# A change to a kernel

A Trainium2 kernel in raw Bass for eight cores. Each change is traced through the code before it is run; then its result is given, and at the end why.

## The inputs

From the reference program:

~~~python
kernel_name = 'mk_adaln_d1_jaxref_2048_7e5292'
~~~

The reference program's inputs, by name, type and shape, before any split over the cores:

~~~text
L0_attn_x: float32 [8, 2048, 2048]
L0_attn_Wq: float32 [2048, 2048]
L0_attn_Wk: float32 [2048, 512]
L0_attn_Wv: float32 [2048, 512]
L0_attn_Wo: float32 [2048, 2048]
L0_ffn_gate_w: float32 [2048, 6144]
L0_ffn_up_w: float32 [2048, 6144]
L0_ffn_down_w: float32 [6144, 2048]
L0_ffn_gate_scale: float32 [6144]
L0_ffn_up_scale: float32 [6144]
L0_ffn_down_scale: float32 [2048]
L0_c: float32 [8, 2048]
L0_wmod: float32 [2048, 12288]
~~~

## The kernel

This version passes the check below. Parts that the changes do not touch are left out, as marked.

~~~python
import math
from contextlib import ExitStack
import numpy as np
import concourse.bass as bass
import concourse.mybir as mybir
from concourse.bass_utils import run_bass_kernel_spmd
F32 = mybir.dt.float32
BF16 = mybir.dt.bfloat16
F8 = mybir.dt.float8e4
AF = mybir.ActivationFunctionType
ALU = mybir.AluOpType
AX = mybir.AxisListType
D = 2048
T = 2048
NK = 16
H, HK, HD = 16, 4, 128
I = 6144
NM = 48
EPS = 1e-5
QSCALE = 1.0 / math.sqrt(HD)
BIG = 1e30
SA, CA, GA_, SB, CB, GB_ = range(6)
_CACHE = {}
MODS = [(v, s) for s in range(4) for v in (SB, CB)]
MOD_STEP = [0, 1, 2, 3, 4, 5, 7, 8]
WB_SEQ = [["wv"] + [("m",) + MODS[i] for i in range(6)] + ["wq2"]
          + [("m", GA_, s) for s in range(4)],
          ["wk", "wq1"] + [("m",) + MODS[i] for i in (6, 7)] + ["wq3"]]
def attention_plan():
    plan = [[] for _ in range(262)]
    def put(tiles, first, slots):
        n = 16 * len(tiles)
        for i in range(n):
            sl = plan[first + i * slots // n]
            tile, kc = tiles[i // 16], i % 16
            if sl and sl[-1][0] == tile:
                sl[-1][2] = kc + 1
            else:
                sl.append([tile, kc, kc + 1])
    for j in range(15):
        tiles = [("q", j + 1, r) for r in range(4)]
        if j in MOD_STEP:
            tiles.append(("m",) + MODS[MOD_STEP.index(j)])
        if j >= 11:
            tiles.insert(4 if j < 14 else 3, ("m", GA_, j - 11))
        put(tiles, 16 * j, 16)
    put([("row", s) for s in range(4)] + [("wo", t) for t in range(4)], 240, 20)
    return plan
PLAN = attention_plan()
HEAD = ([("v", tc) for tc in range(8)]
        + [("k", b, kh) for b in range(2) for kh in range(4)]
        + [t for b in (2, 3) for t in [("v", 4 * b + i) for i in range(4)]
           + [("k", b, kh) for kh in range(4)]])
SA_BEHIND = {("k", 1, 1): 0, ("k", 1, 3): 1, ("v", 9): 2, ("v", 11): 3,
             ("k", 2, 1): 4, ("k", 2, 3): 5, ("v", 13): 6, ("v", 15): 7}
ROOTS = {("v", 1): (4,), ("v", 2): (5,), ("v", 3): (6, 7), ("k", 0, 0): (8,),
         ("k", 0, 1): (9,), ("k", 0, 2): (10,), ("k", 0, 3): (11,), ("v", 9): (12,), ("v", 10): (13,),
         ("v", 11): (14,), ("k", 2, 0): (15,)}
def dense_order():
    order = [("m", CA, s) for s in range(4)]
    for tile in HEAD:
        order.append(tile)
        if tile in SA_BEHIND:
            order.append(("sa", SA_BEHIND[tile]))
    order += [("b", 1), ("b", 0)] + [("q", 0, r) for r in range(4)]
    for sl in PLAN:
        order += [tile for tile, lo, hi in sl if hi == 16]
    order += [("wo", t) for t in range(4, 64)]
    return order
ORDER = dense_order()
IDX = {key: i for i, key in enumerate(ORDER)}
LN1 = [(b, dc) for b in range(4) for dc in range(16)]
LN2_WO = {w0 + i: (16 * b + 2 * i, 16 * b + 2 * i + 2)
          for b, w0 in enumerate((19, 35, 51)) for i in range(8)}
LN2_FF = {2 + i: (48 + 2 * i, 50 + 2 * i) for i in range(8)}
FF_ACC = {52 + 10 * s + i: (s, i) for s in range(4) for i in range(4)}
FF_MOD = {56: 0, 66: 1, 76: 2, 86: 3}
DN_LAG = [6 * tc // 8 for tc in range(8)]
NSL = 262
def pos(b):
    return (b + 2) % 4
def key_blocks(qc):
    return min(qc + 1, 5)
def build():
    nc = bass.Bass("TRN2", target_bir_lowering=False)
    stack = ExitStack()
    def dram(name, shape, dtype, kind):
        return nc.dram_tensor(name, shape, dtype, kind=kind).ap()
    xin = dram("x", [T, D], F32, "ExternalInput")
    wq = dram("wq", [D, H * HD], F32, "ExternalInput")
    wk = dram("wk", [D, HK * HD], F32, "ExternalInput")
    wv = dram("wv", [D, HK * HD], F32, "ExternalInput")
    wo = dram("wo", [H * HD, D], F32, "ExternalInput")
    wmod = dram("wmod", [D, 6 * D], F32, "ExternalInput")
# ... lines 95 to 105 left out
    BASE, LIMIT = 16640, 229344
    def sb(name, shape, dtype, off):
        size = int(np.prod(shape[1:])) * mybir.dt.size(dtype)
        assert off % 32 == 0 and off + size <= LIMIT, (name, off, size)
        return nc.alloc_sbuf_tensor_at(name, shape, dtype, offset=off)
    O_S = BASE
    id_bf = sb("id_bf", [128, 128], BF16, O_S)
# ... lines 113 to 131 left out
    O_C = O_S + 4608
# ... lines 133 to 135 left out
    O_H = O_C + 4096
    h = sb("h", [128, 4, 16, 512], BF16, O_H)
    wos = sb("wos", [128, 4, 16, 512], BF16, O_H)
    fuse = sb("fuse", [128, NM, 1024], BF16, O_H)
    O_A = O_H + 65536
    at = sb("at", [128, 4, 16, 512], BF16, O_A)
    O_K = O_A + 65536
    k_fm = [sb("k_fm%d" % g, [128, T], BF16, off) for g, off in
            enumerate((O_A + 45056, O_A + 61440, O_K + 4096, O_K + 12288))]
    v_two = [sb("v_two0", [128, 2, 8192], BF16, O_A + 12288),
             sb("v_two1", [128, 2, 4096], BF16, O_K)]
    gu8 = sb("gu8", [128, 2, 2, 16, 512], F8, O_A + 32768)
    ga_b = sb("ga_b", [128, D], F32, O_K)
    gb_b = sb("gb_b", [128, D], F32, O_K)
    ds_b = sb("ds_b", [128, 4, 512], F32, O_K + 8192)
    yx = sb("yx", [128, 2, 512], F32, O_K + 8192)
    yt = sb("yt", [128, 2, 512], F32, O_K + 12288)
    O_B = O_K + 16384
    wb = sb("wb", [128, 2, 16, 512], BF16, O_B)
    x1c = [sb("x1c%d" % i, [128, D], F32, off) for i, off in
           enumerate((O_B + 16384, O_B + 24576, O_K + 8192))]
    ws = sb("ws", [128, 16, 512], BF16, O_B + 16384)
    O_Q = O_B + 32768
    q_fm = sb("q_fm", [128, 2, 4, 512], BF16, O_Q)
    s_p = sb("s_p", [128, 3, 640], BF16, O_Q + 8192)
    s_pt = sb("s_pt", [128, 2, 5, 4, 128], BF16, O_Q + 12032)
    h2st = sb("h2st", [128, 3, 512], BF16, O_Q + 16384)
    sy = sb("sy", [128, 2, 512], BF16, O_Q + 19456)
    h2b = [sb("h2b0", [128, 16, 512], BF16, O_B),
           sb("h2b1", [128, 16, 512], BF16, O_Q)]
    wa = [sb("wa%d" % i, [128, 16, 512], BF16, off) for i, off in
          enumerate((O_Q, O_H + 16384, O_H + 32768, O_K))]
    sah = sb("sah", [128, 2, 16, 256], BF16, O_Q)
    xs = [sb("xs%d" % i, [128, D], F32, off) for i, off in
          enumerate((O_A + 4096, O_A + 20480, O_H + 49152, O_H + 57344))]
    wq0 = [sb("wq0%d" % i, [128, 8, 512], BF16, O_A + 16384 * i + 4096)
           for i in range(2)]
    xh_at = [O_A + 16384 * (2 + i // 3) + 4096 * (i % 3) for i in range(6)]
    xh_at += [O_A, O_A + 16384]
    xh1 = [sb("xh1%d" % i, [128, D], BF16, xh_at[i]) for i in range(8)]
    xh2 = [sb("xh2%d" % b, [128, 4, D], BF16, off) for b, off in
           enumerate((O_Q, O_A + 32768, O_A + 49152, O_A))]
    d8 = [sb("d8%d" % i, [128, 8, 512], F8, O_B + 16384 + 4096 * i)
          for i in range(4)]
    d8.append(sb("d84", [128, 8, 512], F8, O_C))
    d8 += [sb("d8%d" % i, [128, 8, 512], F8, O_A + 49152 + 4096 * (i - 5))
           for i in range(5, 8)]
    PSf = nc.alloc_psum_tensor("PSf", [128, 4096], F32)
    def bank(i, w=512):
        return PSf[:, 512 * i:512 * i + w]
    def sem(name):
        return stack.enter_context(nc.semaphore(name))
    d_c = sem("d_c")
    d_k = sem("d_k")
    d_m = sem("d_m")
    d_x = [sem("d_x%d" % i) for i in range(4)]
    d_wa = [sem("d_wa%d" % i) for i in range(4)]
    d_sah = [sem("d_sah%d" % i) for i in range(2)]
    d_wq0 = sem("d_wq0")
    d_wb = [sem("d_wb%d" % i) for i in range(2)]
    d_wo = [sem("d_wo%d" % i) for i in range(4)]
    d_ws = sem("d_ws")
    d_xr = [sem("d_xr%d" % i) for i in range(3)]
# ... lines 199 to 210 left out
    ln_sd = sem("ln_sd")
    ln_rs = sem("ln_rs")
    ln_xh = sem("ln_xh")
    ln_mm = sem("ln_mm")
    ln_ea = sem("ln_ea")
    ln_ed = sem("ln_ed")
    l2_mm = sem("l2_mm")
    l2_ev = sem("l2_ev")
    sa_bf = sem("sa_bf")
    hs_d = sem("hs_d")
    kb_d = sem("kb_d")
    kb_p = sem("kb_p")
    dt_mm = sem("dt_mm")
    dt_fr = [sem("dt_fr%d" % i) for i in range(2)]
    at_qk = sem("at_qk")
    at_mx = sem("at_mx")
    at_ex = sem("at_ex")
    at_nm = sem("at_nm")
    at_tr = sem("at_tr")
    at_te = sem("at_te")
    at_av = sem("at_av")
    at_ae = sem("at_ae")
    wo_x1 = sem("wo_x1")
    ga_di = sem("ga_di")
    one_ok = sem("one_ok")
# ... lines 236 to 246 left out
    def slab(w, c0, n=512):
        return w[:, c0:c0 + n].rearrange("(c p) n -> p c n", p=128)
    def done(*tile):
        return IDX[tile] + 1
    def freed(e, *tile):
        t = IDX[tile]
        e.wait_ge(dt_fr[t % 2], t // 2 + 1)
    def landed(*what):
        key = what[0] if len(what) == 1 else what
        for slot in range(2):
            if key in WB_SEQ[slot]:
                return slot, 16 * (WB_SEQ[slot].index(key) + 1)
    def x1_landed(e):
        e.wait_ge(d_x1[0], 96)
        e.wait_ge(d_x1[1], 80)
        e.wait_ge(d_x1[2], 80)
    def sync_program(e):
        e.dma_start(cvec[:, :], c_p).then_inc(d_c, 16)
        e.dma_start(gsus[:, :], gu_p).then_inc(d_c, 16)
        for n in range(16):
            if n == 4:
                e.wait_ge(d_wb[0], 16)
            if n >= 4:
                e.wait_ge(ln_xh, n - 3)
            e.dma_start(xs[n % 4][:, :],
                        xin[n * 128:(n + 1) * 128, :]).then_inc(d_x[n % 4], 16)
        def load_x(tc):
            e.dma_start(x1c[tc % 3][:, :], xin[tc * 128:(tc + 1) * 128, :]
                        ).then_inc(d_xr[tc % 3], 16)
        def store_h2(i):
            e.wait_ge(l2_ev, i + 1)
            i -= 32
            e.dma_start(h2s[:, i // 16, i % 16, :],
                        h2st[:, i % 3, :]).then_inc(d_hs[i % 3], 16)
        e.wait_ge(dt_mm, done("q", 15, 3))
        load_x(0)
        load_x(1)
# ... lines 284 to 314 left out
            def load_yx(t):
                g = 32 * f + t
                s, tok = t // 8, f * 1024 + t % 8 * 128
                if g >= 2:
                    e.wait_ge(dn_y, g - 1)
                e.dma_start(yx[:, g % 2, :],
                            x1s[tok:tok + 128, s * 512:(s + 1) * 512]
                            ).then_inc(d_yx[g % 2], 16)
# ... lines 323 to 334 left out
    def gpsimd_program(e):
        e.dma_start(id_bf[:, :], ident).then_inc(d_k, 16)
        e.dma_start(s_mask[:, :, :], mask).then_inc(d_m, 16)
        def load_ca(s):
            e.dma_start(wa[s][:, :, :], slab(wmod, CA * D + s * 512)
                        ).then_inc(d_wa[s], 16)
        def load_sa(i):
            if i < 2:
                e.wait_ge(dt_mm, done("m", CA, 0))
            else:
                e.wait_ge(dt_mm, done("sa", i - 2))
            e.dma_start(sah[:, i % 2, :, :], slab(wmod, SA * D + i * 256, 256)
                        ).then_inc(d_sah[i % 2], 16)
        def load_wb(slot, w, c0):
            e.dma_start(wb[:, slot, :, :], slab(w, c0)).then_inc(d_wb[slot], 16)
        def load_mod(v, s):
            load_wb(landed("m", v, s)[0], wmod, v * D + s * 512)
        for s in range(4):
            load_ca(s)
        load_wb(0, wv, 0)
        e.wait_ge(d_x[3], 32)
        load_wb(1, wk, 0)
        for i in range(8):
            load_sa(i)
        e.wait_ge(ln_xh, 16)
        for i in range(2):
            e.dma_start(wq0[i][:, :, :], wq[1024 * i:1024 * (i + 1), 0:512]
                        .rearrange("(c p) n -> p c n", p=128)).then_inc(d_wq0, 16)
        e.wait_ge(dt_mm, done("b", 1))
        load_wb(1, wq, 512)
        e.wait_ge(dt_mm, done("b", 0))
        load_mod(*MODS[0])
        freed(e, "b", 1)
# ... lines 368 to 370 left out
        for i in range(1, 3):
            e.wait_ge(dt_mm, done("m", *MODS[i - 1]))
            load_mod(*MODS[i])
        for i in range(3, 6):
            e.wait_ge(dt_mm, done("m", *MODS[i - 1]))
            load_mod(*MODS[i])
        e.wait_ge(dt_mm, done("m", *MODS[5]))
        load_wb(0, wq, 1024)
        e.wait_ge(dt_mm, done("q", 7, 3))
        load_mod(*MODS[6])
        e.wait_ge(dt_mm, done("m", *MODS[6]))
        load_mod(*MODS[7])
        e.wait_ge(dt_mm, done("m", *MODS[7]))
        load_wb(1, wq, 1536)
        e.wait_ge(dt_mm, done("q", 11, 3))
        load_mod(GA_, 0)
        for s in range(4):
            if s < 3:
                e.wait_ge(dt_mm, done("m", GA_, s))
                load_mod(GA_, s + 1)
            e.wait_ge(dt_mm, done("q", 12 + s, 3))
            e.dma_start(wos[:, s, :, :], slab(wo, s * 512)).then_inc(d_wo[s], 16)
        def load_gu(n):
            p = n % 12
            e.dma_start(gu8[:, n % 2, 0, :, :], slab(gw, p * 512)).then_inc(
                d_gu[n % 2], 16)
            e.dma_start(gu8[:, n % 2, 1, :, :], slab(uw, p * 512)).then_inc(
                d_gu[n % 2], 16)
        def load_d8(n):
            s, pc = n % 24 // 6, n % 6
            o = n - 8
            if o >= 0:
                if o % 6 == 5:
                    e.wait_ge(dn_mm, 8 * (o // 6 + 1))
                else:
                    e.wait_ge(dn_pc, 5 * (o // 6) + o % 6 + 1)
            e.dma_start(d8[n % 8][:, :, :],
                        dw[pc * 1024:(pc + 1) * 1024, s * 512:(s + 1) * 512]
                        .rearrange("(c p) n -> p c n", p=128)).then_inc(
                            d_d8[n % 8], 16)
        def load_gb(s):
            e.dma_start(ws[:, :, :], slab(wmod, GB_ * D + s * 512)).then_inc(d_ws, 16)
# ... lines 413 to 432 left out
        e.wait_ge(dn_mm, 32)
        load_gu(13)
        for p in range(14, 24):
            e.wait_ge(gu_mm, 8 * (p - 1))
            load_gu(p)
        for n in range(24, 48):
            if n == 29:
                e.wait_ge(gu_mm, 192)
            load_d8(n)
    def tensor_program(e):
        def four(dst, chunks, dc):
            for c in range(4):
                mm = e.transpose(dst.bitcast(BF16)[:, c * 128:(c + 1) * 128],
                                 chunks[c][:, dc * 128:(dc + 1) * 128], id_bf[:, :])
            return mm
        def ln1_tile(L):
            b, dc = LN1[L]
            if dc == 0:
                e.wait_ge(ln_xh, 4 * (b + 1))
            if L >= 4:
                e.wait_ge(ln_ea if L % 2 == 0 else ln_ed, L // 2 - 1)
            k = b % 2 * 4
            four(bank(L % 4), xh1[k:k + 4], dc).then_inc(ln_mm, 1)
        def ln2_tile(i, base):
            b, dc = i // 16, i % 16
            if dc == 0:
                e.wait_ge(ln_xh, 20 + 4 * b)
            if i >= 4:
                e.wait_ge(l2_ev, i - 3)
            four(bank(base + i % 4), [xh2[b][:, c, :] for c in range(4)], dc
                 ).then_inc(l2_mm, 1)
        def columns(out, w, vec, n, lo=0, hi=16):
            for i in range(lo * n, hi * n):
                j, kc = i // 16, i % 16
                mm = e.matmul(out[:, j:j + 1], w[:, kc, j * 128:(j + 1) * 128],
                              vec[:, kc:kc + 1], start=(kc == 0), stop=(kc == 15))
            return mm
        def dense(tile, lo=0, hi=16):
            t = IDX[tile]
            out = bank(6 + t % 2)
            if lo == 0 and t >= 2:
                e.wait_ge(dt_fr[t % 2], t // 2)
            if tile[0] == "m" and tile[1] == CA:
                s = tile[2]
                e.wait_ge(d_wa[s], 16)
                mm = columns(out, wa[s], csilb, 4)
            elif tile[0] == "row":
                q = tile[1]
                if lo == 0:
                    e.wait_ge(one_ok, 1)
                    e.wait_ge(ga_di, q + 1)
                for kc in range(lo // 4, hi // 4):
                    mm = e.matmul(out[:, kc * 128:(kc + 1) * 128], ones[:, :],
                                  gdi[:, q % 2, kc, :], start=(kc == 0),
                                  stop=(kc == 3), skip_group_check=True)
            elif tile[0] == "m":
                slot, count = landed(*tile)
                if lo == 0:
                    e.wait_ge(d_wb[slot], count)
                mm = columns(out, wb[:, slot], csilb, 4, lo, hi)
            elif tile[0] == "sa":
                i = tile[1]
                e.wait_ge(d_sah[i % 2], 16 * (i // 2 + 1))
                mm = columns(out, sah[:, i % 2], csilb, 2)
            elif tile[0] == "b":
                mm = columns(out, wb[:, tile[1]], sab, 4)
            elif tile[0] == "v":
                tc = tile[1]
                if tc == 0:
                    e.wait_ge(d_wb[0], 16)
                if tc % 4 == 0:
                    e.wait_ge(ln_ea, 8 * (tc // 4 + 1))
                    e.wait_ge(ln_ed, 8 * (tc // 4 + 1))
                for kc in range(16):
                    mm = e.matmul(out, h[:, tc // 4, kc,
                                         tc % 4 * 128:(tc % 4 + 1) * 128],
                                  wb[:, 0, kc, :],
                                  start=(kc == 0), stop=(kc == 15))
            elif tile[0] == "k":
                tt, kh = tile[1:]
                if tile == ("k", 0, 0):
                    e.wait_ge(d_wb[1], 16)
                for kc in range(16):
                    mm = e.matmul(out, wb[:, 1, kc, kh * 128:(kh + 1) * 128],
                                  h[:, tt, kc, :],
                                  start=(kc == 0), stop=(kc == 15))
            elif tile[0] == "q":
                j, r = tile[1:]
                g, tt = j // 4, j % 4
                if lo == 0 and r == 0:
                    if j == 0:
                        e.wait_ge(d_wq0, 32)
                    if g == 0:
                        e.wait_ge(hs_d, 16 * (tt + 1))
                    elif tt == 0:
                        slot, count = landed("wq%d" % g)
                        e.wait_ge(d_wb[slot], count)
                for kc in range(lo, hi):
                    w = wq0[kc // 8][:, kc % 8, :] if g == 0 else wb[:, g % 2, kc, :]
                    mm = e.matmul(out, w[:, r * 128:(r + 1) * 128], h[:, tt, kc, :],
                                  start=(kc == 0), stop=(kc == 15))
            else:
                tc, s = tile[1] // 4, tile[1] % 4
                if lo == 0 and tc == 0:
                    e.wait_ge(d_wo[s], 16)
                if lo == 0 and s == 0:
                    e.wait_ge(at_ae, 49 + tc)
                for kc in range(lo, hi):
                    mm = e.matmul(out, at[:, pos(tc // 4), kc,
                                          tc % 4 * 128:(tc % 4 + 1) * 128],
                                  wos[:, s, kc, :],
                                  start=(kc == 0), stop=(kc == 15))
            if hi == 16:
                mm.then_inc(dt_mm, 1)
        e.wait_ge(d_k, 16)
        e.wait_ge(c_bf, 1)
        for s in range(4):
            dense(("m", CA, s))
            for L in range(4 * s, 4 * s + 4):
                ln1_tile(L)
        for tile in HEAD:
            dense(tile)
            if tile in SA_BEHIND:
                dense(("sa", SA_BEHIND[tile]))
            if tile == ("v", 3):
                for L in range(16, 32):
                    ln1_tile(L)
            if tile[0] == "k" and 1 <= tile[1] < 3 and tile[2] >= 2:
                for L in range(8 * tile[2] - 16, 8 * tile[2] - 8):
                    ln1_tile(16 * (tile[1] + 1) + L)
        e.wait_ge(sa_bf, 1)
        for i in (1, 0):
            dense(("b", i))
        for r in range(4):
            dense(("q", 0, r))
        for m in range(NSL):
            todo = PLAN[m]
            if m < 256:
                j, r = m // 16, m % 4
                g, qc = j // 4, m // 4 % 16
                if m % 16 < 4:
                    q = IDX["q", j, r]
                    e.wait_ge(dt_fr[q % 2], q // 2 + 1)
                if m == 0:
                    e.wait_ge(kb_d, 1)
                    e.wait_ge(d_m, 16)
                    e.wait_ge(ln_ea, 32)
                    e.wait_ge(ln_ed, 32)
                elif m % 64 == 0:
                    e.wait_ge(kb_p, g)
                if m >= 2:
                    e.wait_ge(at_ex, m - 1)
                nb = key_blocks(qc)
                c0 = qc - nb + 1
                o = m % 2 * 1024
                ql = q_fm[:, j % 2, r, qc % 4 * 128:(qc % 4 + 1) * 128]
                n = min(nb, 4)
# ... lines 590 to 604 left out
            if 2 <= m < 258:
# ... lines 606 to 610 left out
                for b in range(nb):
                    mm = e.transpose(
                        bank(4).bitcast(BF16)[:, b * 128:(b + 1) * 128],
                        s_p[:, it % 3, b * 128:(b + 1) * 128], id_bf[:, :])
                mm.then_inc(at_tr, 1)
            for part in todo[1:]:
                dense(*part)
            if m >= 6 and (m - 6) % 4 == 0 and m - 6 < 256:
# ... lines 619 to 625 left out
                for b in range(nb):
                    mm = e.matmul(
                        bank(5), v_two[g // 2][:, g % 2, (c0 + b) * 128:
                                          (c0 + b + 1) * 128],
                        s_pt[:, k % 2, b, :, :].rearrange("p a b -> p (a b)"),
                        start=(b == 0), stop=(b == nb - 1))
                mm.then_inc(at_av, 1)
        for w in range(4, 64):
            dense(("wo", w))
# ... lines 635 to 637 left out
        for f in range(2):
            for u in range(96):
# ... lines 640 to 651 left out
                for kc in range(16):
                    mm = e.matmul(bank(g % 2 * 2),
                                  gu8[:, p % 2, 0, kc, mi * 128:(mi + 1) * 128],
                                  h2b[tt][:, kc, :],
                                  start=(kc == 0), stop=(kc == 15))
                mm.then_inc(gg_mm, 1)
                if g >= 2:
                    e.wait_ge(gu_fu, g - 1)
                for kc in range(16):
                    mm = e.matmul(bank(g % 2 * 2 + 1),
                                  gu8[:, p % 2, 1, kc, mi * 128:(mi + 1) * 128],
                                  h2b[tt][:, kc, :],
                                  start=(kc == 0), stop=(kc == 15))
                mm.then_inc(gu_mm, 1)
                if f == 0 and u in LN2_FF:
                    for i in range(*LN2_FF[u]):
                        if i < 52:
                            e.wait_ge(dt_fr[0], (len(ORDER) + 1) // 2)
                            e.wait_ge(dt_fr[1], len(ORDER) // 2)
                        ln2_tile(i, 4)
                if f == 0 and u in FF_MOD:
# ... lines 673 to 678 left out
            for rnd in range(24 + DN_LAG[7]):
                for tc in range(8):
# ... lines 681 to 693 left out
                    for mi in range(8):
                        m = pc * 8 + mi
                        mm = e.matmul(bank(tc),
                                      fuse[:, m, tc * 128:(tc + 1) * 128],
                                      d8[g % 8][:, mi, :],
                                      start=(m == 0), stop=(m == NM - 1))
                    if pc == 5:
                        mm.then_inc(dn_mm, 1)
                    elif tc == 7:
                        mm.then_inc(dn_pc, 1)
    def vector_program(e):
        own = [0]
        def mark(ins):
            own[0] += 1
            ins.then_inc(dv, 1)
        def settle():
            e.wait_ge(dv, own[0])
        def spread(n):
            settle()
            mark(e.bn_aggr(mv[:, n, :], bn[:, n % 2, :]))
            settle()
            e.tensor_scalar(vare[:, n:n + 1], mv[:, n, 1:2], EPS, None,
                            ALU.add).then_inc(ln_var, 1)
        def stats(n, tile):
            for i in range(4):
                mark(e.bn_stats(bn[:, n % 2, 6 * i:6 * i + 6],
                                tile[:, 512 * i:512 * (i + 1)]))
            spread(n)
        def inverse(n):
            e.wait_ge(ln_sd, n + 1)
            mark(e.reciprocal(rstd[:, n:n + 1], sd[:, n:n + 1]))
            settle()
        def ln1_chunk(n):
            e.wait_ge(d_x[n % 4], 16 * (n // 4 + 1))
            stats(n, xs[n % 4])
        def ln1_normal(n):
            inverse(n)
            if n in (8, 12):
                e.wait_ge(ln_mm, 16 if n == 8 else 32)
            e.tensor_scalar(xh1[n % 8][:, :], xs[n % 4][:, :], mv[:, n, 0:1],
                            rstd[:, n:n + 1], ALU.subtract,
                            ALU.mult).then_inc(ln_xh, 1)
        def ln1_evict(L):
            b, dc = LN1[L]
            e.wait_ge(ln_mm, L + 1)
            e.tensor_scalar(h[:, b, dc, :], bank(L % 4).bitcast(BF16)[:, 0:512],
                            modc[:, 1, dc:dc + 1], None, ALU.mult
                            ).then_inc(ln_ed, 1)
        def column_evict(tile, dst, plus=0.0):
            t = IDX[tile]
            e.wait_ge(dt_mm, t + 1)
            e.tensor_scalar(dst, bank(6 + t % 2, dst.shape[1]), plus, None,
                            ALU.add).then_inc(dt_fr[t % 2], 1)
        def mod_columns(v, s):
            dst = gac[:, 0, :] if v == GA_ else modc[:, {CA: 1, SB: 2, CB: 3}[v], :]
            column_evict(("m", v, s), dst[:, 4 * s:4 * s + 4],
                         1.0 if v in (CA, CB) else 0.0)
        e.memset(ones[:, :], 1.0).then_inc(one_ok, 1)
        e.wait_ge(c_sil, 1)
        e.wait_ge(d_c, 32)
        e.tensor_scalar(csilb[:, :], csil[:, :], 0.0, None, ALU.add).then_inc(c_bf, 1)
        def ln1_block(b):
            ln1_chunk(4 * b)
            for n in range(4 * b, 4 * b + 4):
                if n % 4 < 3:
                    ln1_chunk(n + 1)
                ln1_normal(n)
        ln1_block(0)
        e.wait_ge(d_k, 16)
        for s in range(4):
            mod_columns(CA, s)
            freed(e, "m", CA, s)
            for L in range(4 * s + 1, 4 * s + 4, 2):
                ln1_evict(L)
        ln1_block(1)
        for tile in HEAD:
            if tile == ("v", 3):
                for L in range(17, 32, 2):
                    ln1_evict(L)
                ln1_block(2)
            if tile[0] == "k" and 1 <= tile[1] < 3 and tile[2] >= 2:
                b, kh = tile[1:]
                for L in range(8 * kh - 15, 8 * kh - 8, 2):
                    ln1_evict(16 * (b + 1) + L)
            if tile in SA_BEHIND:
                i = SA_BEHIND[tile]
                column_evict(("sa", i), modc[:, 0, 2 * i:2 * i + 2])
            if tile == ("k", 1, 3):
                ln1_chunk(12)
                ln1_chunk(13)
                ln1_normal(12)
                ln1_chunk(14)
# ... lines 786 to 793 left out
        e.tensor_scalar(sab[:, :], modc[:, 0, :], 0.0, None, ALU.add).then_inc(sa_bf, 1)
        def shift(b, dc):
            e.tensor_scalar(h[:, b, dc, :], h[:, b, dc, :], modc[:, 0, dc:dc + 1],
                            None, ALU.add).then_inc(hs_d, 1)
        for b in range(3):
            for dc in range(16):
                shift(b, dc)
        def q_evict(j, r):
            t = IDX["q", j, r]
            e.wait_ge(dt_mm, t + 1)
            e.tensor_scalar(q_fm[:, j % 2, r, :], bank(6 + t % 2), -QSCALE, None,
                            ALU.mult).then_inc(dt_fr[t % 2], 1)
        def gate_row(dst, src, sg):
            settle()
            mark(e.tensor_scalar(sg, src, 0.0, 2.0, ALU.is_ge, ALU.mult))
            settle()
            return e.scalar_tensor_tensor(dst, sg, 1.0, src, ALU.subtract, ALU.mult)
        def ga_gate():
            x, sg, a = (gac[:, i, :] for i in range(3))
            for s in range(4):
                freed(e, "m", GA_, s)
            mark(gate_row(a, x, sg))
            settle()
            mark(e.tensor_scalar(a, a, 0.25, None, ALU.max))
            settle()
            mark(e.scalar_tensor_tensor(a, sg, 1.0, a, ALU.subtract, ALU.mult))
            settle()
        def ga_diagonals(q):
            if q >= 2:
                e.wait_ge(dt_mm, done("row", q - 2))
            for kc in range(4):
                ins = e.tensor_scalar(gdi[:, q % 2, kc, :], id_bf[:, :],
                                      gac[:, 2, 4 * q + kc:4 * q + kc + 1], None,
                                      ALU.mult)
            ins.then_inc(ga_di, 1)
        def ga_evict(q):
            t = IDX["row", q]
            e.wait_ge(dt_mm, t + 1)
            e.tensor_scalar(ga_b[:, q * 512:(q + 1) * 512], bank(6 + t % 2), 0.0, None,
                            ALU.add).then_inc(dt_fr[t % 2], 1)
        def wo_evict(w):
            tc, s = w // 4, w % 4
            t = IDX["wo", w]
            x1 = x1c[tc % 3][:, s * 512:(s + 1) * 512]
            if w < 4:
                freed(e, "row", s)
            e.wait_ge(dt_mm, t + 1)
            e.tensor_tensor(wot[:, w % 2, :], bank(6 + t % 2),
                            ga_b[:, s * 512:(s + 1) * 512],
                            ALU.mult).then_inc(dt_fr[t % 2], 1)
            e.wait_ge(dt_fr[t % 2], t // 2 + 1)
            if s == 0:
                e.wait_ge(d_xr[tc % 3], 16 * (tc // 3 + 1))
# ... lines 847 to 851 left out
        def ln2_scale(n):
            inverse(n)
            e.tensor_scalar(nmr[:, n:n + 1], mv[:, n, 0:1], rstd[:, n:n + 1], -1.0,
                            ALU.mult, ALU.mult).then_inc(ln_rs, 1)
# ... lines 856 to 913 left out
        for f in range(2):
            for u in range(96):
# ... lines 916 to 923 left out
                if f == 0 and u in FF_ACC:
# ... lines 925 to 929 left out
                    for kc in range(4 * i, 4 * i + 4):
                        settle()
                        if kc == 0:
                            mark(e.tensor_scalar(gacc[:, :], ws[:, 0, :],
                                                 csil[:, 0:1], None, ALU.mult))
                        elif kc < 15:
                            mark(e.scalar_tensor_tensor(
                                gacc[:, :], ws[:, kc, :], csil[:, kc:kc + 1],
                                gacc[:, :], ALU.mult, ALU.add))
                        else:
                            e.scalar_tensor_tensor(
                                gacc[:, :], ws[:, kc, :], csil[:, kc:kc + 1],
                                gacc[:, :], ALU.mult, ALU.add).then_inc(gb_ac, 1)
                if f == 0 and u in FF_MOD:
                    s = FF_MOD[u]
                    dst = gb_b[:, s * 512:(s + 1) * 512]
                    e.wait_ge(gb_mm, s + 1)
                    e.wait_ge(d_ds, 64)
                    sg = ds_b[:, s - 1, :] if s else gb_b[:, 1536:2048]
                    mark(gate_row(dst, bank(4 + s), sg))
                    settle()
                    mark(e.scalar_tensor_tensor(dst, dst, 0.25, ds_b[:, s, :],
                                                ALU.max, ALU.mult))
                    settle()
                    e.scalar_tensor_tensor(dst, sg, 1.0, dst, ALU.subtract,
                                           ALU.mult).then_inc(gb_ok, 1)
            for t in range(32):
# ... lines 957 to 959 left out
                if g >= 2:
                    e.wait_ge(d_y[g % 2], 16 * (g // 2))
                e.tensor_tensor(yt[:, g % 2, :], bank(t % 8),
                                gb_b[:, s * 512:(s + 1) * 512],
                                ALU.mult).then_inc(dn_ev, 1)
                e.wait_ge(dn_ev, g + 1)
                e.wait_ge(d_yx[g % 2], 16 * (g // 2 + 1))
                e.tensor_tensor(yt[:, g % 2, :], yt[:, g % 2, :], yx[:, g % 2, :],
                                ALU.add).then_inc(dn_y, 1)
    def scalar_program(e):
        def root(n):
            e.wait_ge(ln_var, n + 1)
            e.sqrt(sd[:, n:n + 1], vare[:, n:n + 1]).then_inc(ln_sd, 1)
        def ln1_evict(L):
            b, dc = LN1[L]
            e.wait_ge(ln_mm, L + 1)
            e.activation(h[:, b, dc, :], bank(L % 4).bitcast(BF16)[:, 0:512],
                         AF.Identity, bias=0.0,
                         scale=modc[:, 1, dc:dc + 1]).then_inc(ln_ea, 1)
        def ln2_normal(n):
            e.wait_ge(ln_rs, n - 15)
            e.activation(xh2[n // 4 - 4][:, n % 4, :], x1c[(n - 16) % 3][:, :],
                         AF.Identity, bias=nmr[:, n:n + 1],
                         scale=rstd[:, n:n + 1]).then_inc(ln_xh, 1)
        def ln2_evict(i, base):
            b, dc = i // 16, i % 16
            e.wait_ge(l2_mm, i + 1)
            if b < 2:
                dst = h2b[b][:, dc, :]
            else:
                k = i - 32
                dst = h2st[:, k % 3, :]
                if k >= 3:
                    e.wait_ge(d_hs[k % 3], 16 * (k // 3))
            e.activation(dst, bank(base + i % 4).bitcast(BF16)[:, 0:512],
                         AF.Identity, bias=modc[:, 2, dc:dc + 1],
                         scale=modc[:, 3, dc:dc + 1]).then_inc(l2_ev, 1)
        def v_evict(tc):
            t = IDX["v", tc]
            e.wait_ge(dt_mm, t + 1)
            for i in range(2):
                ins = e.copy(v_two[i][:, :, tc * 128:(tc + 1) * 128],
                             bank(6 + t % 2)[:, i * 256:(i + 1) * 256]
                             .rearrange("p (a b) -> p a b", a=2))
            ins.then_inc(dt_fr[t % 2], 1)
        def k_evict(tt, kh):
            t = IDX["k", tt, kh]
            e.wait_ge(dt_mm, t + 1)
            e.copy(k_fm[kh][:, tt * 512:(tt + 1) * 512],
                   bank(6 + t % 2)).then_inc(dt_fr[t % 2], 1)
        e.wait_ge(d_c, 32)
        e.activation(csil[:, :], cvec[:, :], AF.Silu, bias=0.0,
                     scale=1.0).then_inc(c_sil, 1)
        for n in range(4):
            root(n)
        for s in range(4):
            freed(e, "m", CA, s)
            for L in range(4 * s, 4 * s + 4, 2):
                ln1_evict(L)
        for tile in HEAD:
            if tile[0] == "v":
                v_evict(tile[1])
            else:
                k_evict(*tile[1:])
            for n in ROOTS.get(tile, ()):
                root(n)
            if tile == ("v", 3):
                for L in range(16, 32, 2):
                    ln1_evict(L)
            if tile[0] == "k" and 1 <= tile[1] < 3 and tile[2] >= 2:
                tt, kh = tile[1:]
                for L in range(8 * kh - 16, 8 * kh - 8, 2):
                    ln1_evict(16 * (tt + 1) + L)
        for m in range(258):
            if m >= 2:
                it = m - 2
                quad = it // 4
                nb = key_blocks(quad % 16)
                e.wait_ge(at_tr, it + 1)
                if it % 4 == 0 and quad >= 2:
                    e.wait_ge(at_av, quad - 1)
                e.copy(s_pt[:, quad % 2, 0:nb, it % 4, :],
                       bank(4).bitcast(BF16)[:, 0:128 * nb].rearrange(
                           "p (a b) -> p a b", a=nb)).then_inc(at_te, 1)
            if m < 256:
# ... lines 1045 to 1063 left out
        for f in range(2):
            for u in range(96):
# ... lines 1066 to 1068 left out
                if g >= 2:
                    e.wait_ge(gu_fu, g - 1)
                e.activation(sy[:, g % 2, :], bank(g % 2 * 2), AF.Silu, bias=0.0,
                             scale=gsus[:, m:m + 1]).then_inc(gu_si, 1)
                if f == 0 and u in LN2_FF:
# ... lines 1074 to 1083 left out
def _host_consts():
    i = np.arange(128)[:, None]
    j = np.arange(128)[None, :]
    mask = np.zeros((128, 2, 128), np.float32)
    mask[:, 0, :] = np.where(j > i, 0.0, BIG)
    mask[:, 1, :] = np.where(j <= i, 0.0, BIG)
    return mask, np.eye(128, dtype=np.float32)
# ... lines 1091 to 1123 left out
~~~

## The check

Each version is built for the chip and then run in the instruction-level simulator with its race detector on. The run must end, and the outputs must be finite and agree with the reference within bounds. A version can fail by a data race, a semaphore race, a deadlock, NaN or inf, wrong values, a read of memory that it has not written, or a refusal by the build. The simulator fills memory that was never written with NaN and refuses most reads of bytes that still belong to an earlier tile. The race detector takes semaphore waits and drains, with what follows from them, as order. Queue order serves between TensorE's matmuls and transposes, except in the row-tile case below; on another engine it does not order a compute instruction's write after an earlier compute instruction's read, whatever the distance. It also counts as data races, when nothing orders them, two engines on one PSUM bank and 32-partition quadrant, reads included; two matmuls from different row tiles of one tiling mode into one bank and quadrant; and two Pool instructions in which different Q7 cores both read or both write the same 16 partitions, the cores being counted from each operand's start partition. A wait on an engine's compute instruction covers its earlier compute instructions. Most reads of SBUF or PSUM bytes last written under another tensor's name are refused, padding included.

## Change 1, to the kernel above

~~~diff
--- before.py
+++ after.py
@@ -47,13 +47,13 @@
     put([("row", s) for s in range(4)] + [("wo", t) for t in range(4)], 240, 20)
     return plan
 PLAN = attention_plan()
-HEAD = ([("v", tc) for tc in range(8)]
+HEAD = ([("v", tc) for tc in range(4, 8)]
         + [("k", b, kh) for b in range(2) for kh in range(4)]
         + [t for b in (2, 3) for t in [("v", 4 * b + i) for i in range(4)]
            + [("k", b, kh) for kh in range(4)]])
 SA_BEHIND = {("k", 1, 1): 0, ("k", 1, 3): 1, ("v", 9): 2, ("v", 11): 3,
              ("k", 2, 1): 4, ("k", 2, 3): 5, ("v", 13): 6, ("v", 15): 7}
-ROOTS = {("v", 1): (4,), ("v", 2): (5,), ("v", 3): (6, 7), ("k", 0, 0): (8,),
+ROOTS = {("k", 0, 0): (8,),
          ("k", 0, 1): (9,), ("k", 0, 2): (10,), ("k", 0, 3): (11,), ("v", 9): (12,), ("v", 10): (13,),
          ("v", 11): (14,), ("k", 2, 0): (15,)}
 def dense_order():
@@ -69,7 +69,8 @@
     return order
 ORDER = dense_order()
 IDX = {key: i for i, key in enumerate(ORDER)}
-LN1 = [(b, dc) for b in range(4) for dc in range(16)]
+LN1 = [(b, 4 * s + i) for s in range(4) for b in range(2) for i in range(4)]
+LN1 += [(b, dc) for b in range(2, 4) for dc in range(16)]
 LN2_WO = {w0 + i: (16 * b + 2 * i, 16 * b + 2 * i + 2)
           for b, w0 in enumerate((19, 35, 51)) for i in range(8)}
 LN2_FF = {2 + i: (48 + 2 * i, 50 + 2 * i) for i in range(8)}
@@ -164,7 +165,7 @@
     h2b = [sb("h2b0", [128, 16, 512], BF16, O_B),
            sb("h2b1", [128, 16, 512], BF16, O_Q)]
     wa = [sb("wa%d" % i, [128, 16, 512], BF16, off) for i, off in
-          enumerate((O_Q, O_H + 16384, O_H + 32768, O_K))]
+          enumerate((O_Q, O_B + 16384, O_H + 32768, O_K))]
     sah = sb("sah", [128, 2, 16, 256], BF16, O_Q)
     xs = [sb("xs%d" % i, [128, D], F32, off) for i, off in
           enumerate((O_A + 4096, O_A + 20480, O_H + 49152, O_H + 57344))]
@@ -183,6 +184,9 @@
     PSf = nc.alloc_psum_tensor("PSf", [128, 4096], F32)
     def bank(i, w=512):
         return PSf[:, 512 * i:512 * i + w]
+    def lnb(L):
+        o = L % 2 * 512
+        return bank(L % 4 // 2).bitcast(BF16)[:, o:o + 512]
     def sem(name):
         return stack.enter_context(nc.semaphore(name))
     d_c = sem("d_c")
@@ -220,6 +224,8 @@
     hs_d = sem("hs_d")
     kb_d = sem("kb_d")
     kb_p = sem("kb_p")
+    v0_mm = sem("v0_mm")
+    v0_ev = sem("v0_ev")
     dt_mm = sem("dt_mm")
     dt_fr = [sem("dt_fr%d" % i) for i in range(2)]
     at_qk = sem("at_qk")
@@ -264,8 +270,8 @@
         e.dma_start(cvec[:, :], c_p).then_inc(d_c, 16)
         e.dma_start(gsus[:, :], gu_p).then_inc(d_c, 16)
         for n in range(16):
-            if n == 4:
-                e.wait_ge(d_wb[0], 16)
+            if n == 8:
+                e.wait_ge(d_wa[3], 16)
             if n >= 4:
                 e.wait_ge(ln_xh, n - 3)
             e.dma_start(xs[n % 4][:, :],
@@ -349,10 +355,10 @@
             e.dma_start(wb[:, slot, :, :], slab(w, c0)).then_inc(d_wb[slot], 16)
         def load_mod(v, s):
             load_wb(landed("m", v, s)[0], wmod, v * D + s * 512)
+        load_wb(0, wv, 0)
         for s in range(4):
             load_ca(s)
-        load_wb(0, wv, 0)
-        e.wait_ge(d_x[3], 32)
+        e.wait_ge(dt_mm, done("m", CA, 1))
         load_wb(1, wk, 0)
         for i in range(8):
             load_sa(i)
@@ -442,7 +448,7 @@
     def tensor_program(e):
         def four(dst, chunks, dc):
             for c in range(4):
-                mm = e.transpose(dst.bitcast(BF16)[:, c * 128:(c + 1) * 128],
+                mm = e.transpose(dst[:, c * 128:(c + 1) * 128],
                                  chunks[c][:, dc * 128:(dc + 1) * 128], id_bf[:, :])
             return mm
         def ln1_tile(L):
@@ -452,14 +458,14 @@
             if L >= 4:
                 e.wait_ge(ln_ea if L % 2 == 0 else ln_ed, L // 2 - 1)
             k = b % 2 * 4
-            four(bank(L % 4), xh1[k:k + 4], dc).then_inc(ln_mm, 1)
+            four(lnb(L), xh1[k:k + 4], dc).then_inc(ln_mm, 1)
         def ln2_tile(i, base):
             b, dc = i // 16, i % 16
             if dc == 0:
                 e.wait_ge(ln_xh, 20 + 4 * b)
             if i >= 4:
                 e.wait_ge(l2_ev, i - 3)
-            four(bank(base + i % 4), [xh2[b][:, c, :] for c in range(4)], dc
+            four(bank(base + i % 4).bitcast(BF16), [xh2[b][:, c, :] for c in range(4)], dc
                  ).then_inc(l2_mm, 1)
         def columns(out, w, vec, n, lo=0, hi=16):
             for i in range(lo * n, hi * n):
@@ -498,8 +504,6 @@
                 mm = columns(out, wb[:, tile[1]], sab, 4)
             elif tile[0] == "v":
                 tc = tile[1]
-                if tc == 0:
-                    e.wait_ge(d_wb[0], 16)
                 if tc % 4 == 0:
                     e.wait_ge(ln_ea, 8 * (tc // 4 + 1))
                     e.wait_ge(ln_ed, 8 * (tc // 4 + 1))
@@ -546,17 +550,26 @@
                 mm.then_inc(dt_mm, 1)
         e.wait_ge(d_k, 16)
         e.wait_ge(c_bf, 1)
+        def first_values(s):
+            if s == 0:
+                e.wait_ge(d_wb[0], 16)
+            e.wait_ge(ln_ea, 4 * s + 2)
+            e.wait_ge(ln_ed, 4 * s + 2)
+            for tc in range(4):
+                for kc in range(4 * s, 4 * s + 4):
+                    mm = e.matmul(bank(2 + tc), h[:, 0, kc, tc * 128:(tc + 1) * 128],
+                                  wb[:, 0, kc, :], start=(kc == 0), stop=(kc == 15))
+                if s == 3:
+                    mm.then_inc(v0_mm, 1)
         for s in range(4):
             dense(("m", CA, s))
-            for L in range(4 * s, 4 * s + 4):
+            for L in range(8 * s, 8 * s + 8):
                 ln1_tile(L)
+            first_values(s)
         for tile in HEAD:
             dense(tile)
             if tile in SA_BEHIND:
                 dense(("sa", SA_BEHIND[tile]))
-            if tile == ("v", 3):
-                for L in range(16, 32):
-                    ln1_tile(L)
             if tile[0] == "k" and 1 <= tile[1] < 3 and tile[2] >= 2:
                 for L in range(8 * tile[2] - 16, 8 * tile[2] - 8):
                     ln1_tile(16 * (tile[1] + 1) + L)
@@ -574,6 +587,7 @@
                     q = IDX["q", j, r]
                     e.wait_ge(dt_fr[q % 2], q // 2 + 1)
                 if m == 0:
+                    e.wait_ge(v0_ev, 4)
                     e.wait_ge(kb_d, 1)
                     e.wait_ge(d_m, 16)
                     e.wait_ge(ln_ea, 32)
@@ -736,7 +750,7 @@
         def ln1_evict(L):
             b, dc = LN1[L]
             e.wait_ge(ln_mm, L + 1)
-            e.tensor_scalar(h[:, b, dc, :], bank(L % 4).bitcast(BF16)[:, 0:512],
+            e.tensor_scalar(h[:, b, dc, :], lnb(L),
                             modc[:, 1, dc:dc + 1], None, ALU.mult
                             ).then_inc(ln_ed, 1)
         def column_evict(tile, dst, plus=0.0):
@@ -759,18 +773,15 @@
                     ln1_chunk(n + 1)
                 ln1_normal(n)
         ln1_block(0)
+        ln1_block(1)
         e.wait_ge(d_k, 16)
         for s in range(4):
             mod_columns(CA, s)
             freed(e, "m", CA, s)
-            for L in range(4 * s + 1, 4 * s + 4, 2):
+            for L in range(8 * s + 1, 8 * s + 8, 2):
                 ln1_evict(L)
-        ln1_block(1)
+        ln1_block(2)
         for tile in HEAD:
-            if tile == ("v", 3):
-                for L in range(17, 32, 2):
-                    ln1_evict(L)
-                ln1_block(2)
             if tile[0] == "k" and 1 <= tile[1] < 3 and tile[2] >= 2:
                 b, kh = tile[1:]
                 for L in range(8 * kh - 15, 8 * kh - 8, 2):
@@ -973,7 +984,7 @@
         def ln1_evict(L):
             b, dc = LN1[L]
             e.wait_ge(ln_mm, L + 1)
-            e.activation(h[:, b, dc, :], bank(L % 4).bitcast(BF16)[:, 0:512],
+            e.activation(h[:, b, dc, :], lnb(L),
                          AF.Identity, bias=0.0,
                          scale=modc[:, 1, dc:dc + 1]).then_inc(ln_ea, 1)
         def ln2_normal(n):
@@ -995,13 +1006,18 @@
                          AF.Identity, bias=modc[:, 2, dc:dc + 1],
                          scale=modc[:, 3, dc:dc + 1]).then_inc(l2_ev, 1)
         def v_evict(tc):
-            t = IDX["v", tc]
-            e.wait_ge(dt_mm, t + 1)
+            if tc < 4:
+                e.wait_ge(v0_mm, tc + 1)
+                src = bank(2 + tc)
+            else:
+                t = IDX["v", tc]
+                e.wait_ge(dt_mm, t + 1)
+                src = bank(6 + t % 2)
             for i in range(2):
                 ins = e.copy(v_two[i][:, :, tc * 128:(tc + 1) * 128],
-                             bank(6 + t % 2)[:, i * 256:(i + 1) * 256]
+                             src[:, i * 256:(i + 1) * 256]
                              .rearrange("p (a b) -> p a b", a=2))
-            ins.then_inc(dt_fr[t % 2], 1)
+            ins.then_inc(*((v0_ev, 1) if tc < 4 else (dt_fr[t % 2], 1)))
         def k_evict(tt, kh):
             t = IDX["k", tt, kh]
             e.wait_ge(dt_mm, t + 1)
@@ -1010,12 +1026,14 @@
         e.wait_ge(d_c, 32)
         e.activation(csil[:, :], cvec[:, :], AF.Silu, bias=0.0,
                      scale=1.0).then_inc(c_sil, 1)
-        for n in range(4):
+        for n in range(8):
             root(n)
         for s in range(4):
             freed(e, "m", CA, s)
-            for L in range(4 * s, 4 * s + 4, 2):
+            for L in range(8 * s, 8 * s + 8, 2):
                 ln1_evict(L)
+        for tc in range(4):
+            v_evict(tc)
         for tile in HEAD:
             if tile[0] == "v":
                 v_evict(tile[1])
@@ -1023,9 +1041,6 @@
                 k_evict(*tile[1:])
             for n in ROOTS.get(tile, ()):
                 root(n)
-            if tile == ("v", 3):
-                for L in range(16, 32, 2):
-                    ln1_evict(L)
             if tile[0] == "k" and 1 <= tile[1] < 3 and tile[2] >= 2:
                 tt, kh = tile[1:]
                 for L in range(8 * kh - 16, 8 * kh - 8, 2):
~~~

### Trace

1. Hunks in order.
- `HEAD` starts at v 4 and `ROOTS` loses v 1 to 3, so `ORDER`/`IDX` shift by four.
- `LN1` interleaves blocks 0 and 1, four columns each per s.
- `wa[1]` moves to O_B+16384.
- New `lnb(L)` puts two transposed tiles in one PSUM bank, in banks 0 and 1.
- New semaphores are `v0_mm` and `v0_ev`.
- The sync queue's gate at n == 4 becomes a gate at n == 8 on `d_wa[3]`.
- gpsimd loads wv first, and wk waits on CA 1.
- `four` takes a bf16 destination.
- The wait in v 0 moves into `first_values`, which uses banks 2 to 5.
- m == 0 gains a wait on `v0_ev`.
- Both evictions read `lnb(L)`; DVE runs `ln1_block(1)` early; ACT takes eight roots early and evicts v 0 to 3 separately.

2. Indices. With 4 CA tiles, v 4 is t = 4 (bank 6) and waits `dt_fr[0]` >= 2, which CA 0 and CA 2 supply. v 5 waits `dt_fr[1]` >= 2, from CA 1 and CA 3. No surviving printed use of `done("v", ...)` names tc below 4, and `v_evict` avoids `IDX` there. The numbering is consistent.

3. LN1 counts. L = 0..3 is block 0 dc 0..3, L = 4..7 is block 1 dc 0..3, L = 8 is block 0 dc 4, L = 31 is block 1 dc 15, and L = 32 is block 2 dc 0. At L = 0 the wait is `ln_xh` 4, at L = 4 it is 8. Reuse: tile L waits for `L // 2 - 1` increments of its parity's semaphore. L = 4 needs `ln_ea` 1, which is tile 0; L = 31 needs `ln_ed` 14, which is tile 27. So the same half of the same bank is free before it is rewritten.

4. Is the other half free? Computing `bank(L % 4 // 2)`: L = 0 and L = 1 give bank 0, L = 2 and L = 3 give bank 1. The offset `L % 2 * 512` in bf16 elements is the first or second 1 KiB of the 2 KiB bank. Even L is evicted by ACT, odd L by DVE. All 128 partitions are involved, so every quadrant is shared.

PE on s = 0: `ln1_tile(0)` ends in `ln_mm` = 1, then `ln1_tile(1)` has no wait at all, since `if L >= 4` is false. ACT's `ln1_evict(0)` waits only `ln_mm` >= 1 plus the earlier `freed` on CA 0. Nothing orders ACT's read of bank 0 with PE's write of tile 1 into bank 0. Before the change tile 1 went to bank 1.

5. The two readers in the same place. ACT reads tile 0 after `ln_mm` >= 1; DVE reads tile 1 after `ln_mm` >= 2. ACT's eviction increments `ln_ea`, DVE's `ln_ed`, and neither engine waits on the other's semaphore around these lines. Both read bank 0, so they also conflict.

A middle trip: PE's L = 12 writes the first half of bank 0 after `ln_ea` >= 5 (tile 8 evicted by ACT). Tile 9 sits in the second half and is evicted by DVE as the fifth `ln_ed`; the wait for it, `ln_ed` >= 5, comes only at L = 13. So PE may write bank 0 while DVE reads it. At the last early pair, L = 30 and 31 share bank 1 in the same manner. The Trainium skill's PSUM page says that accesses by two different engines to one bank and quadrant collide even on disjoint columns, reads against reads included. This is a data race on every schedule of the ordering graph.

6. Does something stop the run before that, such as a cycle? DVE runs `ln1_block(0)` and `ln1_block(1)`; these need x 0..7 and roots 0..7. ACT gives `for n in range(8)` first, after the Silu. Loads 4..7 need `ln_xh` 1..4, which block 0 gives. The n == 8 gate needs only `d_wa[3]`, whose load has no wait before it on gpsimd. wk waits for CA 1, which needs `d_wa[1]` and the constants. No cycle appears up to the tiles.

7. Later waits. `ln1_block(2)` needs roots 8 to 11, after k (0,0) to (0,3) on ACT; v 4 to 7 and those k tiles need ACT's own evictions, not DVE's. v 4 waits `ln_ea` and `ln_ed` 16, met by L = 31. Its n == 8 wait on `ln_mm` 16 would be too low for overwriting xh1[0], whose last reader is L = 27. However, DVE evicted L = 31 just earlier, having waited `ln_mm` >= 32, which covers it.

8. `wa[1]` over `wb` slot 1: `wb` is 32768 bytes from O_B, so slot 1 is exactly O_B+16384 to +32768. wk is loaded after `e.wait_ge(dt_mm, done("m", CA, 1))`, the last read of `wa[1]`. The move also takes it out of h block 1, now written earlier. `wa[3]` at O_K meets v_two1 and k_fm, written only after `v0_mm` or `dt_mm`, later than CA 3 on PE.

9. `first_values`. For s it waits `ln_ea` and `ln_ed` 4s+2: s = 0 covers L = 0..3, s = 3 waits 14 and covers L = 24..27. Those are block 0, dc 4s to 4s+3. Banks 2 to 5 each hold one group, start at kc 0 and stop at kc 15, with no transpose in those banks between. ACT reads after `v0_mm` tc+1. While ACT reads bank 2, PE writes bank 3, then 4 and 5, then banks 6 and 7: distinct banks. `e.wait_ge(v0_ev, 4)` guards attention's first use.

10. Operand legality. Each transpose writes 128 bf16 elements at unit step from a 256-byte multiple, so pairs fill aligned words; reads of bf16 PSUM are allowed. `ln2_tile` keeps its bank by adding `.bitcast(BF16)` at the call. No printed build rule is broken here.

11. Weighing: the buffer moves, counts and new values path close. The packed banks do not: step 4's pair, PE writing `lnb(1)` against ACT reading `lnb(0)`, lacks order from the first tiles, and step 5 adds ACT against DVE. The forecast is a data race on PSUM bank 0, met at the start of the first layer norm.

Verdict before the run: it fails with a data race (chance of passing: 4 in 100).

### Result

The version failed with a data race.

~~~text
PsumBankConflict: PSUM bank conflict (core 0): Activation READ(PSf) and the earlier PE WRITE(PSf) both use PSUM bank 0, partitions 0-31, and nothing orders them: the earlier instruction is PE instruction #72 and engine Activation is only synchronized with PE instructions through #68.
Prior Instruction I-892 :  PE Matmult out=[dt.bfloat16@PSf_set+896:[[8192, 128], [1, 128]]] in=[dt.bfloat16@id_bf_43_set:[[128, 128], [1, 128]], dt.bfloat16@xh13_108_set+128:[[2048, 128], [1, 128]]] start_tensor_calc=True stop_tensor_calc=True is_transpose=True tile_size=(128, 128) tile_position=(0, 0)  update:S[ln_mm]++1
Current Instruction I-22646 : ACT Activation out=[dt.bfloat16@h_66_set:[[32768, 128], [1, 512]]] in=[dt.bfloat16@PSf_set:[[8192, 128], [1, 512]], 0, dt.float32@modc_49_set+16:[[64, 128], [1, 1]], 0] func=ActivationFunctionType.Identity  update:S[ln_ea]++1
~~~

## Trying a fix

Step 4 found this: PE #72, offset 896 (512+384), is the last transpose of `lnb(1)`; Activation reads `lnb(0)`, synchronized only through #68. Step 5 adds the second reader. Each bank needs one reader, reading after both halves are written; PE must wait until both are evicted.

~~~diff
--- before.py
+++ after.py
@@ -186,6 +186,6 @@
         return PSf[:, 512 * i:512 * i + w]
     def lnb(L):
-        o = L % 2 * 512
-        return bank(L % 4 // 2).bitcast(BF16)[:, o:o + 512]
+        o = L // 2 % 2 * 512
+        return bank(L % 2).bitcast(BF16)[:, o:o + 512]
     def sem(name):
         return stack.enter_context(nc.semaphore(name))
@@ -457,5 +457,5 @@
                 e.wait_ge(ln_xh, 4 * (b + 1))
             if L >= 4:
-                e.wait_ge(ln_ea if L % 2 == 0 else ln_ed, L // 2 - 1)
+                e.wait_ge(ln_ea if L % 2 == 0 else ln_ed, L // 4 * 2)
             k = b % 2 * 4
             four(lnb(L), xh1[k:k + 4], dc).then_inc(ln_mm, 1)
@@ -750,5 +750,5 @@
         def ln1_evict(L):
             b, dc = LN1[L]
-            e.wait_ge(ln_mm, L + 1)
+            e.wait_ge(ln_mm, L // 4 * 4 + 3 + L % 2)
             e.tensor_scalar(h[:, b, dc, :], lnb(L),
                             modc[:, 1, dc:dc + 1], None, ALU.mult
@@ -984,5 +984,5 @@
         def ln1_evict(L):
             b, dc = LN1[L]
-            e.wait_ge(ln_mm, L + 1)
+            e.wait_ge(ln_mm, L // 4 * 4 + 3 + L % 2)
             e.activation(h[:, b, dc, :], lnb(L),
                          AF.Identity, bias=0.0,
~~~

Bank 0 now belongs to ACT and bank 1 to DVE. Tiles 0 and 2 are written before ACT reads at `ln_mm` 3, tiles 1 and 3 before DVE reads at 4; tile 4 waits for `ln_ea` 2, tile 5 for `ln_ed` 2. Each loop holds whole groups of four, so no cycle arises, and the totals used by `first_values` stay. The left-out lines and a second, hidden fault are the remaining risk. Chance of passing: 86 in 100.

The patched version passed the check.

The pass confirms the bank split with the changed waits: one reader per bank, which starts once both halves are written, and PE back in a bank only after both are evicted. This cures the fault and keeps the packing. It gives up refilling one half while the other is still unread. One reader per bank is this patch's choice: two engines may read one bank if waits order their accesses. No other printed place needs mending. No hunk was tested alone, and the patched version was not run on a chip.

## Why change 1 failed

The deciding rule comes from the check's statement and from the Trainium skill's PSUM page: two engines on one bank and quadrant conflict even on disjoint columns, two reads included. Before the change `bank(L % 4)` gave each tile its own bank, and `L // 2 - 1` waited for tile L-4, the last one in it.

The PSUM page measured such overlaps on trn2 raising `PSUM_COLLISION`, with most colliding reads wrong, so a chip would be harmed wherever the accesses overlap (not run).

The trace in hindsight. The forecast was right, by the real cause; step 4 decided it. Step 5's further pairs, ACT against DVE and PE's L = 12 against DVE's tile 9, hold in the code, but no message shows them. The patched version has neither: DVE's `ln1_evict` no longer touches bank 0, and L = 12 waits for `ln_ea` 6, with tile 9 in bank 1.

Step 6: "which needs `d_wa[1]` and the constants" is incomplete: on PE, CA 1 also stands behind tiles 0 to 7 and `first_values(0)`, which wait for `ln_xh` 8 and `d_wb[0]` 16. Still no cycle.

Step 7: "need ACT's own evictions, not DVE's" is false: v 4 waits for `ln_ed` 16 and `dt_fr[0]` 2, both DVE's, issued before `ln1_block(2)`.

The patch leaves the buffer moves and the values path unchanged; the pass settles those doubts for the simulator.

To carry over. When a change packs two tiles into one PSUM bank, check each tile's writes and reads against every access to the other tile by another engine, two reads included, by bank and quadrant; a wait that frees only the same half does not order them.
